# A change to a kernel

A Trainium2 kernel in raw Bass. Each change is traced through the code before it is run; then its result is given, and at the end why.

## The inputs

From the reference program:

~~~python
kernel_name = 'mk_xattn_ffn_d2_seqx_r4_353de1'
~~~

The reference program's inputs, by name, type and shape:

~~~text
x: float32 [8, 256, 512]
ctx_2048: float32 [8, 256, 512]
L0_xattn_theta_w: float32 [128, 256]
L0_xattn_theta_b: float32 [128]
L0_xattn_phi_w: float32 [128, 256]
L0_xattn_phi_b: float32 [128]
L0_xattn_g_w: float32 [128, 256]
L0_xattn_g_b: float32 [128]
L0_xattn_ln_gamma: float32 [128, 512]
L0_xattn_ln_beta: float32 [128, 512]
L0_xattn_out_w: float32 [256, 128]
L0_xattn_out_b: float32 [256]
L0_ffn_w_gating: float32 [2, 512, 2048]
L0_ffn_w_linear: float32 [2048, 512]
L1_xattn_gamma: float32 []
L1_ffn_gate_w: float32 [8, 512]
L1_ffn_gate_b: float32 [8]
L1_ffn_bias: float32 [8]
L1_ffn_w1: float32 [8, 352, 512]
L1_ffn_b1: float32 [8, 352]
L1_ffn_w2: float32 [8, 512, 352]
L1_ffn_b2: float32 [8, 512]
~~~

## The kernel

This version passes the check below. Parts that the changes do not touch are left out, as marked.

~~~python
import math
from contextlib import ExitStack
from dataclasses import dataclass
import concourse.bass as bass
from concourse import mybir
F32 = mybir.dt.float32
BF16 = mybir.dt.bfloat16
F8 = mybir.dt.float8e4
U32 = mybir.dt.uint32
ALU = mybir.AluOpType
ACT = mybir.ActivationFunctionType
AX = mybir.AxisListType
P = 128
# ... lines 14 to 18 left out
def wait(eng, sem, value):
    if isinstance(value, int) and value <= 0:
        return
    eng.wait_ge(sem, value)
def wait_apart(eng, *counts):
    for sem, value in counts:
        wait(eng, sem, value)
    eng.nop(nofuse=True)
class Room:
    def __init__(self, *areas):
        self.areas, self.at = areas, [0] * len(areas)
# ... lines 30 to 43 left out
class LastBatch:
    batches: int
    tensor: object
    output: object
    stored: object
    scalar: object
# ... lines 50 to 62 stand in the diff
    if True:
        def sb(name, shape, dt=F32):
            return early.take(shape, dt)
        def kept(name, shape, dt=F32):
            return late.take(shape, dt)
        def sem(name):
            return st.enter_context(nc.semaphore("l0_" + name))
# ... lines 70 to 85 left out
        negm = sb("negm", [P, TC])
# ... lines 87 to 89 left out
        ln_s, r0, sr, rs = (sb(n, [L, D]) for n in ("ln_s", "recip", "sr", "rs"))
        wo = kept("wo", [L, S])
# ... lines 92 to 100 left out
        R, ST, PV, SM = banks.R, banks.ST, banks.PV, banks.SM
        A = [banks.A[:, k, :] for k in range(2)]
        x_ok = [sem(f"x{k}") for k in range(3)]
# ... lines 104 to 111 left out
        ln_s_ok, r0_ok, sr_ok = sem("ln_s"), sem("r0"), sem("sr")
        a_ps, max_ok, mhi_ok, mlo_ok, mrow_ps, mrow_ok = (sem(n) for n in ("aps", "max", "mhi", "mlo", "mrps", "mrok"))
# ... lines 114 to 127 left out
        def _(sp):
            for c in range(DC):
                sp.dma_start(X[:, c, :], x_in[:, c, :]).then_inc(x_ok[0], 16)
            sp.dma_start(wt[:, 0], w["theta_w"].rearrange("(c p) l -> p c l", p=P)).then_inc(theta_in, 16)
            def load(i, par):
                wait(sp, theta_ps, i - 1)
                wait(sp, ctx_added, i - 1)
                sp.dma_start(ctxb[par][:, :, :], ctx_in[:, bass.ds(i * DC, DC), :]).then_inc(ctx_ok[par], 16)
# ... lines 136 to 138 left out
            for c, loaded in enumerate((ctx_first, ctx_ok[0])):
                sp.dma_start(ctxb[0][:, c, :], ctx_in[:, c, :]).then_inc(loaded, 16)
            for k, name in ((1, "phi_w"), (2, "g_w")):
                sp.dma_start(wt[:, k], w[name].rearrange("(c p) l -> p c l", p=P)).then_inc(w_in[k - 1], 16)
            sp.dma_start(X[:, DC:2 * DC, :], x_in[:, DC:2 * DC, :]).then_inc(x_ok[1], 16)
# ... lines 144 to 147 left out
            sp.dma_start(X[:, 2 * DC:B * DC, :], x_in[:, 2 * DC:B * DC, :]).then_inc(x_ok[2], 16)
# ... lines 149 to 151 left out
        def mean_of(pe, n):
            pe.wait_ge(taggr_ok, n)
            pe.wait_ge(sr_ok, n)
            pe.matmul(SM[:, 0:1], mean_f[:, :], tmv[:, 0:1], start=True, stop=True).then_inc(mean_ps, 1)
# ... lines 156 to 163 left out
        def sums_of(pe, i):
            pe.wait_ge(row_sum, i)
            pe.matmul(SM[:, :], ones_f[:, :], psa[:, :], start=True, stop=True).then_inc(sum_ps, 1)
        def variance_of(pe, n):
            pe.wait_ge(dev_ok, 3 * n)
            pe.matmul(SM[:, 1:2], mean_f[:, :], dev[:, 1:2], start=True, stop=True).then_inc(var_ps, 1)
        def out_of(pe, n, banks):
            pe.wait_ge(wo_in, 16)
            pe.wait_ge(h_ok, n)
            for o in range(2):
                wait(pe, res_ok, 2 * n - 2)
                pe.matmul(banks[o][:, :], wo[:, o * P:(o + 1) * P], h[:, :], start=True, stop=True).then_inc(out_ps, 1)
        @block.tensor
        def _(pe):
            def chunk_of_a(i, j):
                wait(pe, max_ok, TC * i + j - 1)
                pe.matmul(A[j % 2][:, :], theta_h[:, j * P:(j + 1) * P], phi_h[:, :], start=True, stop=True).then_inc(a_ps, 1)
# ... lines 181 to 188 left out
            def scores(i, c):
# ... lines 190 to 196 left out
                pe.matmul(ST[c % 2][:, :], ones_b[:, :], mrow[:, :], start=False, stop=True).then_inc(st_ps, 1)
            def step(i, par, half, now, back, back2, more):
                first = isinstance(i, int) and i == 0
# ... lines 200 to 255 left out
                if back2:
                    pe.wait_ge(max_ok, TC * i + TC)
# ... lines 258 to 298 left out
        def _(act):
# ... lines 300 to 303 left out
            act.wait_ge(x_ok[0], 16 * DC)
            act.dma_start(wo[:, :], w["out_w"]).then_inc(wo_in, 16)
            def high_x(i, par):
# ... lines 307 to 309 left out
                act.activation(xh[par][:, :, :], xln[:, :, :], ACT.Copy).then_inc(xh_ok, 1)
# ... lines 311 to 313 left out
            def step(i, par, half, now, back, back2, more):
# ... lines 315 to 321 left out
                act.activation(gx[:, :, :], R[0][:, :], ACT.Copy).then_inc(g_ok, 1)
                act.wait_ge(mrow_ps, i + 1)
                act.activation(mrow[0:2, :], R[1][0:2, :], ACT.Copy).then_inc(mrow_ok, 1)
                if back:
                    act.wait_ge(sum_ps, i)
                    act.activation(ln_s[:, :], SM[:, :], ACT.Ln).then_inc(ln_s_ok, 1)
                wait(act, row_sum, i)
                for c in range(TC):
                    act.wait_ge(st_ps, TC * i + c + 1)
                    act.activation(pt[:, c, :], ST[c % 2][:, :], ACT.Exp).then_inc(exp_ok, 1)
# ... lines 332 to 345 left out
            act.activation(ln_s[:, :], SM[:, :], ACT.Ln).then_inc(ln_s_ok, 1)
# ... lines 347 to 355 left out
        def deviations(dve, n):
            dve.wait_ge(mean_ps, n)
            dve.tensor_copy(mu[:, :], SM[:, 0:1]).then_inc(dev_ok, 1)
# ... lines 359 to 363 left out
        def variance(dve, n):
            dve.wait_ge(var_ps, n)
            dve.tensor_scalar(dev[:, 0:1], SM[:, 1:2], EPS, None, ALU.add).then_inc(var_ok, 1)
# ... lines 367 to 376 left out
        def normalized(dve, i):
            dve.wait_ge(r0_ok, i)
            dve.tensor_tensor(sr[:, :], SM[:, :], r0[:, :], ALU.mult).then_inc(sr_ok, 1)
# ... lines 380 to 400 left out
        def _(dve):
            dve.memset(ones_b[:, :], 1.0).then_inc(ones_ok, 1)
            def statistics(i):
                for c in range(DC):
                    if isinstance(i, int) and i == 0:
                        dve.wait_ge(x_ok[0], 16 * DC)
                    if isinstance(i, int) and i in (1, 2):
                        dve.wait_ge(x_ok[i], 16)
# ... lines 409 to 434 left out
            def step(i, par, half, now, back, back2, more):
# ... lines 436 to 441 left out
                for j in range(TC):
                    dve.wait_ge(a_ps, TC * i + j + 1)
                    dve.tensor_reduce(negm[:, j:j + 1], A[j % 2][:, :], AX.X, ALU.max, negate=True).then_inc(max_ok, 1)
                    if sooner and j == 1:
                        G.statistics(dve, X, 0, 0)
                dve.wait_ge(max_ok, TC * i + TC)
                wait(dve, mrow_ps, i)
                dve.tensor_copy(mhl[:, :, 0], negm[:, :]).then_inc(mhi_ok, 1)
                dve.wait_ge(mhi_ok, i + 1)
                dve.tensor_tensor(mhl[:, :, 1], negm[:, :], mhl[:, :, 0], ALU.subtract).then_inc(mlo_ok, 1)
# ... lines 452 to 504 left out
        def root_of(pool, n):
            pool.wait_ge(var_ok, n)
            pool.tensor_tensor(trs[:, :], dev[:, 0:1], neg_half[:, 0:1], ALU.pow).then_inc(trs_ok, 1)
        @block.gpsimd
        def _(pool):
            constants(pool)
            pool.memset(mrow[:, :], 0.0).then_inc(ones_ok, 2)
            def row_rstd(i):
                pool.wait_ge(veps_ok, i + 1)
                wait(pool, ln_ok, 2 * i)
                pool.tensor_tensor(rstd[:, :], veps[:, :], neg_half[:, 0:DC], ALU.pow).then_inc(rstd_ok, 1)
# ... lines 516 to 553 left out
class ExpertWeights:
    def __init__(self, sb, D, H, E):
        self.FC, self.HC, self.H, self.E, self.D = D // P, -(-H // P), H, E, D
        self.full = (self.HC - 1) * D
        self.rest = H - (self.HC - 1) * P + 1
        self.w1 = [sb(f"w1{n}", [P, E, self.FC * H], BF16) for n in ("h", "l")]
        self.w2 = [sb(f"w2{n}", [P, E, self.HC * D], BF16) for n in ("h", "l")]
class GroupOperands:
    G = 4
    def __init__(self, nc, st, banks, xb, ident_b, neg_half, D, HC):
        G, FC = self.G, D // P
        def sb(name, shape, dt=F32):
            return st.enter_context(nc.sbuf_tensor("f0_" + name, shape, dt))
        def sem(name):
            return st.enter_context(nc.semaphore("f0_" + name))
        self.HC, self.ident_b, self.neg_half = HC, ident_b, neg_half
        self.st6 = sb("st6", [P, G, 6])
        self.mv = sb("mv", [P, G, 2])
        self.veps = sb("veps", [P, G])
        self.rstd = sb("rstd", [P, G])
        self.x8 = sb("x8", [P, G, D], F8)
        self.xb = xb
        self.xt8 = sb("xt8", [P, FC, G * P], F8)
        self.TP = [banks.A[:, k, :].bitcast(BF16).rearrange("p (f t) -> p f t", f=2) for k in range(2)]
        self.stat_ok, self.aggr_ok, self.veps_ok, self.rstd_ok, self.x8_ok, self.xb_ok = (
            sem(n) for n in ("stat", "aggr", "veps", "rstd", "x8", "xb"))
        self.turned_ps, self.xt_ok, self.up_ps = sem("turned"), sem("xt"), sem("ups")
# ... lines 581 to 599 left out
    def power(self, pool, g):
        pool.wait_ge(self.veps_ok, g + 1)
        wait(pool, self.x8_ok, g * self.G)
        pool.tensor_tensor(self.rstd[:, :], self.veps[:, :], self.neg_half[:, 0:self.G], ALU.pow).then_inc(self.rstd_ok, 1)
# ... lines 604 to 612 left out
    def spread(self, act, g):
        for k in range(2):
            act.wait_ge(self.turned_ps, 2 * g + k + 1)
            wait(act, self.up_ps, g * self.HC)
            act.activation(self.xt8[:, 2 * k:2 * k + 2, :], self.TP[k][:, :, :], ACT.Copy, saturate=False).then_inc(self.xt_ok, 1)
def gated_ffn(nc, block, banks, ops, last, st, X, wg8, wl8, w8_ok, fill, fill_spare, F, ctx_in, ident_f, neg_half, EW, w1, w2, w2b, D, HID, NT):
    FC = D // P
    HC = HID // P
    G = ops.G
    NG = NT // G
    TOK = G * P
    if True:
        def sb(name, shape, dt=F32):
            return st.enter_context(nc.sbuf_tensor("f0_" + name, shape, dt))
        def sem(name):
            return st.enter_context(nc.semaphore("f0_" + name))
# ... lines 629 to 633 left out
        stage1 = sb("stage1", [P, EW.FC * EW.H])
        stage2 = sb("stage2", [P, EW.HC * D])
        xt8, xt_ok, up_ps = ops.xt8, ops.xt_ok, ops.up_ps
        TPF, GP, UP, YP = banks.A, banks.ST, banks.R, [banks.PV, banks.SM]
        gate_ps, gate_ok, up_ok = (sem(n) for n in ("gps", "gate", "up"))
# ... lines 639 to 641 left out
        def _(sp):
            for e in range(EW.E):
                if e == EW.E - 1:
                    F.load_keys(sp, ctx_in, 0)
# ... lines 646 to 648 left out
                sp.dma_start(stage2[:, 0:EW.full], w2[e]).then_inc(s2_in, 16)
                for rows in (slice(0, EW.rest - 1), slice(EW.rest - 1, EW.rest)):
                    sp.dma_start(stage2[rows, EW.full:EW.full + D], w2b[e, rows]).then_inc(s2_in, 16)
# ... lines 652 to 655 left out
            F.load_stack(sp, 0, F.stack, F.parts, F.stack_ok)
            F.load_keys(sp, ctx_in, 1)
            sp.wait_ge(F.mrow_ok, 1)
            F.place_rows(sp, F.stack, F.mrow, F.row_in)
        def groups(eng, group):
# ... lines 661 to 667 stand in the diff
            def first_maxima(k):
                j, half = k // 2, k % 2
# ... lines 670 to 679 stand in the diff
                pe.matmul(TPF[0:F.HU * F.TC, 0, 0:P], F.negm[:, :, :].rearrange("p h j -> p (h j)"), ident_f[:, :],
                          start=True, stop=True).then_inc(F.rows_ps, 1)
            def group(g, more):
# ... lines 683 to 685 left out
                for m in range(HC):
                    for side, bank, read, made in ((0, GP, gate_ok, gate_ps), (1, UP, up_ok, up_ps)):
# ... lines 688 to 694 left out
                if more:
                    ops.turn(pe, g + 1)
                for r in range(G):
                    for m in range(HC):
                        if not more and r * HC + m in MAXIMA_AT:
                            first_maxima(MAXIMA_AT.index(r * HC + m))
                        if not more and r * HC + m == ROWS_AT:
# ... lines 702 to 714 left out
        def _(act):
            def group(g, more):
                for m in range(HC):
                    act.wait_ge(gate_ps, g * HC + m + 1)
                    wait(act, prod_ok, g * HC + m - 1)
                    act.activation(gate[m % 2][:, :], GP[m % 2][:, :], ACT.Gelu_apprx_tanh).then_inc(gate_ok, 1)
                    act.wait_ge(up_ps, g * HC + m + 1)
                    act.activation(up[m % 2][:, :], UP[m % 2][:, :], ACT.Copy).then_inc(up_ok, 1)
                    if g == 0:
                        last.scalar(act, m)
                    if not more and m == HC // 4:
                        F.high_keys(act, F.parts, 0)
                    if not more and m == HC // 2:
                        F.high_queries(act, F.parts, 0)
                if more:
                    ops.spread(act, g + 1)
# ... lines 731 to 739 stand in the diff
                    if g == 0 and r == 0:
                        last.scalar(act, HC)
            groups(act, group)
        @block.vector
        def _(dve):
            def split(e, part):
                full, rest = slice(0, EW.full), slice(EW.full, EW.full + D)
                if part == 0:
                    dve.wait_ge(s1_in, 16 * e + 16)
                    dve.tensor_copy(EW.w1[0][:, e, :], stage1[:, :]).then_inc(hi_ok, 1)
                if part == 1:
                    dve.wait_ge(hi_ok, 3 * e + 1)
                    dve.tensor_tensor(EW.w1[1][:, e, :], stage1[:, :], EW.w1[0][:, e, :], ALU.subtract).then_inc(lo1_ok, 1)
                for n, (rows, cols) in enumerate(((P, full), (EW.rest, rest))):
                    if part == 2 + 2 * n:
                        dve.wait_ge(s2_in, 48 * e + 48)
                        dve.tensor_copy(EW.w2[0][0:rows, e, cols], stage2[0:rows, cols]).then_inc(hi_ok, 1)
                    if part == 3 + 2 * n:
                        dve.wait_ge(hi_ok, 3 * e + 2 + n)
                        dve.tensor_tensor(EW.w2[1][0:rows, e, cols], stage2[0:rows, cols], EW.w2[0][0:rows, e, cols], ALU.subtract)\
                            .then_inc(lo2_ok, 1)
            LATE = (1, 2, 3, 4, 5, 6, 9, 10, 12, 13, 14, 15)
            def group(g, more):
                wait(dve, y_ps, g * G)
                for m in range(HC):
                    dve.wait_ge(gate_ok, g * HC + m + 1)
# ... lines 766 to 771 left out
                    if more:
# ... lines 773 to 784 left out
                    if more and HC - 6 <= m:
                        split(2 * g, m - (HC - 6))
                    if not more and m in LATE:
                        split(2 * g + LATE.index(m) // 6, LATE.index(m) % 6)
                    if not more and m == 0:
                        F.statistics(dve, X, 0)
                    if not more and m == 7:
                        F.queries(dve, X, 0)
                    if not more and m == 11:
                        F.statistics(dve, X, 1)
                dve.wait_ge(h8_ok, g * HC + HC)
                if more:
                    for part in range(6):
                        split(2 * g + 1, part)
                    if g == 0:
                        last.vector(dve, HC)
# ... lines 801 to 810 stand in the diff
        def _(pool):
            def group(g, more):
                if g == 0:
                    last.gpsimd(pool, last.batches - 1)
                if more:
# ... lines 816 to 818 left out
                if not more:
                    pool.wait_ge(res_ok, g * G)
                    pool.memset(F.stack[F.M0:F.M0 + 1, 0, :, :], 1.0).then_inc(F.set_ok, 1)
                    pool.wait_ge(F.set_ok, 1)
                    F.power(pool, neg_half, 0)
                    F.low_keys(pool, F.parts, 0)
# ... lines 825 to 830 stand in the diff
            groups(pool, group)
    return range(ops.stat_ok.num, lo2_ok.num + 1)
class FirstUnit:
    def __init__(self, nc, st, D, DH):
        HU, TC = P // DH, D // P
        def sb(name, shape, dt=F32):
            return st.enter_context(nc.sbuf_tensor("h_" + name, shape, dt))
        def sem(name):
            return st.enter_context(nc.semaphore("h_" + name))
        self.HU, self.TC, self.DH, self.M0 = HU, TC, DH, 3 * DH
        self.stack = sb("stack", [P, 2, HU, D], BF16)
        self.wide = sb("wide", [P, 6 * D])
        parts = [self.wide[:, 2 * k * D:2 * (k + 1) * D].bitcast(BF16).rearrange("p (n d) -> p n d", d=D) for k in range(2)]
        self.parts, self.parts1 = parts
        self.kf, self.qf = self.wide[:, 4 * D:5 * D], self.wide[:, 5 * D:6 * D]
        self.st6, self.mv, self.veps, self.rstd = sb("st6", [P, 6]), sb("mv", [P, 2]), sb("veps", [P, 1]), sb("rstd", [P, 1])
        self.negm = sb("negm", [P, HU, TC])
        self.mrow = sb("mrow", [HU * TC, P], BF16)
        self.kf_ok, self.stack_ok, self.row_in, self.set_ok = sem("kf"), sem("stack0"), sem("row0"), sem("set")
        self.stat_ok, self.aggr_ok, self.veps_ok, self.rstd_ok, self.qf_ok = (sem(n) for n in ("stat", "aggr", "veps", "rstd", "qf"))
        self.kh_ok, self.kl_ok, self.qh_ok, self.ql_ok = (sem(n) for n in ("kh", "kl", "qh", "ql"))
        self.a_ps, self.max_ok, self.rows_ps, self.mrow_ok = (sem(n) for n in ("aps", "max", "rows", "mrow"))
    def load_keys(self, sp, ctx_in, u):
        wait(sp, self.kl_ok, u)
        sp.dma_start(self.kf[:, :], ctx_in[:, u, :]).then_inc(self.kf_ok, 16)
    def load_stack(self, sp, u, stack, parts, stack_ok):
        for h in range(self.HU):
            of_head = slice(self.DH * h, self.DH * h + self.DH)
            for r, (keys, queries) in enumerate(((0, 2), (1, 2), (0, 3))):
                sp.dma_start(stack[self.DH * r:self.DH * r + self.DH, :, h, :], parts[of_head, keys:queries + 1:queries - keys, :])\
# ... lines 861 to 870 left out
    def queries(self, dve, X, u):
        dve.wait_ge(self.rstd_ok, u + 1)
        wait(dve, self.ql_ok, u)
        dve.tensor_scalar(self.qf[:, :], X[:, u, :], self.mv[:, 0:1], self.rstd[:, :], ALU.subtract, ALU.mult).then_inc(self.qf_ok, 1)
    def power(self, pool, neg_half, u):
        pool.wait_ge(self.veps_ok, u + 1)
        wait(pool, self.qf_ok, u)
        pool.tensor_tensor(self.rstd[:, :], self.veps[:, :], neg_half[:, 0:1], ALU.pow).then_inc(self.rstd_ok, 1)
    def high_keys(self, act, parts, u):
        act.wait_ge(self.kf_ok, 16 * u + 16)
        act.activation(parts[:, 0, :], self.kf[:, :], ACT.Copy).then_inc(self.kh_ok, 1)
    def high_queries(self, act, parts, u):
        act.wait_ge(self.qf_ok, u + 1)
        act.activation(parts[:, 2, :], self.qf[:, :], ACT.Copy).then_inc(self.qh_ok, 1)
    def low_keys(self, pool, parts, u):
        pool.wait_ge(self.kh_ok, u + 1)
        pool.tensor_tensor(parts[:, 1, :], self.kf[:, :], parts[:, 0, :], ALU.subtract).then_inc(self.kl_ok, 1)
    def low_queries(self, pool, parts, u):
        pool.wait_ge(self.qh_ok, u + 1)
        pool.tensor_tensor(parts[:, 3, :], self.qf[:, :], parts[:, 2, :], ALU.subtract).then_inc(self.ql_ok, 1)
class FirstTiles:
    AHEAD = 4
    TAGS = 8
    def __init__(self, nc, st, F, R, D, H, E):
        self.R = R
        self.room = st.enter_context(nc.sbuf_tensor("t_room", [P, 8 * D], F32))
        self.b1s = F.wide[:, 0:E * H].rearrange("p (e h) -> p e h", e=E)
        tiles = F.stack[:, :, :, :].rearrange("p a h d -> p (a h d)").rearrange("p (k c t) -> p k c t", k=self.AHEAD, t=P)
        self.xt = [tiles[:, k] for k in range(self.AHEAD)]
        self.tags = [st.enter_context(nc.sbuf_tensor(f"t_tag{k}", [P, R.tag], F32)) for k in range(self.TAGS)]
        self.b1_in = st.enter_context(nc.semaphore("t_b1"))
        self.xt_in = [st.enter_context(nc.semaphore(f"t_xt{k}")) for k in range(self.AHEAD)]
        self.tag_in = [st.enter_context(nc.semaphore(f"t_tag{k}")) for k in range(self.TAGS)]
    def load_tile(self, sp, slots_x, row, i):
        D = self.R.tag_at
        sp.dma_start_transpose(self.xt[i % self.AHEAD], slots_x[bass.ds(row, P), 0:D].bitcast(BF16)).then_inc(self.xt_in[i % self.AHEAD], 16)
    def load_tag(self, sp, slots_x, row, i):
        D = self.R.tag_at
        sp.dma_start(self.tags[i % self.TAGS][:, :], slots_x[bass.ds(row, P), D:D + self.R.tag]).then_inc(self.tag_in[i % self.TAGS], 16)
    def row_of(self, sp, slots_x, i):
        return sp.value_load(self.R.row[0:1, i:i + 1], min_val=0, max_val=slots_x.shape[0] - P)
class ExpertTiles:
    YS = 8
    def __init__(self, nc, st, R, T, EW, ident_b, TILES, rooms):
        def sem(name):
            return st.enter_context(nc.semaphore("ex_" + name))
        self.R, self.T, self.TILES, self.ident_b = R, T, TILES, ident_b
        self.D, self.E, self.H, self.FC, self.HC = EW.D, EW.E, EW.H, EW.FC, EW.HC
        self.HL = self.H - (self.HC - 1) * P
        self.HW = self.HC * P
        self.w1, self.w2 = EW.w1, EW.w2
        self.pre, self.hf, self.hh, self.hl, self.ht, self.y = (rooms[n] for n in ("pre", "hf", "hh", "hl", "ht", "y"))
        self.HP, self.HT, self.YP = (rooms[n] for n in ("HP", "HT", "YP"))
        self.edge_ok = sem("edge")
        self.added = [sem("added0"), sem("added1")]
        self.h_ps, self.pre_ok, self.hf_ok, self.hh_ok, self.hl_ok, self.ht_ps, self.ht_ok, self.y_ps, self.y_ok = (
            sem(n) for n in ("hps", "pre", "hf", "hh", "hl", "htps", "ht", "yps", "y"))
# ... lines 928 to 931 left out
    def load(self, sp, slots_x, i):
        T = self.T
        row = T.row_of(sp, slots_x, i)
        wait(sp, self.h_ps, i - T.AHEAD + 1)
# ... lines 936 to 939 left out
    def hidden(self, pe, i):
        T = self.T
        e = self.expert(pe, i)
        pe.wait_ge(T.xt_in[i % T.AHEAD], 16 * (i // T.AHEAD + 1))
# ... lines 944 to 970 left out
    def silu(self, act, i):
# ... lines 972 to 978 left out
        act.activation(self.hh[i % 2][:, 0:self.H], self.hf[i % 2][:, :], ACT.Copy).then_inc(self.hh_ok, 1)
# ... lines 980 to 983 left out
    def edges(self, dve):
        for parts, one in ((self.hh, 1.0), (self.hl, 0.0)):
            for b in parts:
                dve.memset(b[:, self.H:self.H + 1], one).then_inc(self.edge_ok, 1)
                dve.memset(b[:, self.H + 1:self.HW], 0.0).then_inc(self.edge_ok, 1)
    def bias(self, dve, i):
# ... lines 990 to 992 left out
        if i == 0:
            dve.wait_ge(self.T.b1_in, 16)
        dve.tensor_tensor(self.pre[i % 2][:, None, :], self.HP[i % 2][:, None, 0:self.H], self.T.b1s[:, bass.ds(e, 1), :], ALU.add)\
# ... lines 996 to 1000 left out
    def weighted(self, dve, i):
        T = self.T
        e = self.expert(dve, i)
        dve.wait_ge(self.y_ps, i + 1)
        dve.wait_ge(T.tag_in[i % T.TAGS], 16 * (i // T.TAGS + 1))
        if i >= self.YS:
            self.landed(dve, i - self.YS)
        dve.tensor_scalar(self.y[i % self.YS][:, :], self.YP[i % 2][:, :], T.tags[i % T.TAGS][:, bass.ds(e + 1, 1)], None, ALU.mult)\
            .then_inc(self.y_ok, 1)
    def add(self, pool, out, i):
        T = self.T
        before = pool.value_load(self.R.ready[0:1, i:i + 1], min_val=16, max_val=16 * self.TILES) if i >= 3 else None
        pool.wait_ge(T.tag_in[i % T.TAGS], 16 * (i // T.TAGS + 1))
# ... lines 1014 to 1021 left out
        pool.indirect_dma_start(out=out, out_offset=bass.IndirectOffsetOnAxis(ap=T.tags[i % T.TAGS][:, 0:1].bitcast(U32), axis=0),
                                in_=self.y[i % self.YS][:, :], in_offset=None, compute_op=ALU.add).then_inc(self.added[i % 2], 16)
class Routing:
    def __init__(self, slot, expert, row, ready, capacity, D, E):
        self.slot, self.expert, self.row, self.ready, self.capacity = slot, expert, row, ready, capacity
# ... lines 1027 to 1033 stand in the diff
    NU = X.shape[1]
    STEPS = HU * TC
    CYCLES = STEPS // 2
    SCALE = float(DH) ** -0.5
    M0 = 3 * DH
    RING = 2
    KEPT = 8
    EARLY = 2
    ROWS_AT = 12
# ... lines 1043 to 1050 left out
    for u in range(NU):
        for s in range(STEPS):
            if s == ROWS_AT:
# ... lines 1054 to 1073 left out
    st = ExitStack()
    with st:
        def sb(name, shape, dt=F32):
            return st.enter_context(nc.sbuf_tensor("l1_" + name, shape, dt))
        def ps(name, shape, dt=F32):
            return st.enter_context(nc.psum_tensor("l1_" + name, shape, dt))
        def sem(name):
            return st.enter_context(nc.semaphore("l1_" + name))
# ... lines 1082 to 1084 left out
        parts = [F.parts, F.parts1]
        kh, kl, qh, ql = ([p[:, n] for p in parts] for n in range(4))
        negm = [F.negm, sb("negm1", [P, HU, TC])]
        mrow = [F.mrow, sb("mrow1", [HU * TC, P], BF16)]
        PT = [[T.room[:, (HU * r + h) * D:(HU * r + h + 1) * D] for h in range(HU)] for r in range(RING)]
        pvs = [sb(f"pvs{k}", [P, D]) for k in range(2)]
        sums, r0, sr = (sb(n, [P, D]) for n in ("sums", "r0", "sr"))
# ... lines 1092 to 1100 left out
        which, which_f = sb("which", [P, 4, 8], U32), sb("which_f", [P, NU, 2])
# ... lines 1102 to 1105 left out
        before, ones_b = sb("before", [P, P], BF16), sb("ones_b", [P, P], BF16)
# ... lines 1107 to 1113 left out
        expert_f, skip_f, row_f = sb("expert_f", [P, TILES]), sb("skip_f", [P, TILES]), sb("row_f", [P, TILES])
        parity = sb("parity", [P, TILES + 1])
        turn_at = sb("turn_at", [P, TILES])
        gate_parts = [sb(f"weight{k}", [P, 4, E]) for k in range(2)]
        den = sb("den", [P, 4, 1])
# ... lines 1119 to 1125 stand in the diff
        H, HW = b1.shape[1] // E, EW.HC * P
        passed, skipped = (T.room[:, 2 * D + k * TILES * E:2 * D + (k + 1) * TILES * E].rearrange("p (t e) -> p t e", e=E) for k in range(2))
        last_stack = stack[1][:, :, :, :].rearrange("p a h d -> p (a h d)")
        first_room = T.room[:, 0:2 * D].bitcast(BF16)
# ... lines 1130 to 1133 left out
        tiles = ExpertTiles(nc, st, R, T, EW, ident_b, TILES, {
# ... lines 1135 to 1139 left out
            "y": [T.room[:, (4 + k) * D:(5 + k) * D] for k in range(4)] + [pvs[0], pvs[1], sums, r0],
            "HP": [A[0][:, k, :] for k in range(2)],
            "HT": [four(A[1][:, k, 0:HW].bitcast(BF16)) for k in range(2)],
            "YP": [PV, SM]})
# ... lines 1144 to 1148 left out
        a_ps, max_ok = F.a_ps, F.max_ok
        b_ps, b_ok = sem("bps"), sem("bok")
        pv_ps, sum_ps, pv_ok, sums_ok = (sem(n) for n in ("pvps", "sumps", "pv", "sums"))
        ln_ok, r0_ok, sr_ok, vr_ok, ng_ok = (sem(n) for n in ("ln", "r0", "sr", "vr", "ng"))
        tx_ok, res_ok = sem("tx"), sem("res")
        w_in, const_ok, start_ok = sem("w"), sem("const"), sem("start")
        rstat_ok, raggr_ok, rveps_ok, rrstd_ok, xn_ok = (sem(n) for n in ("rstat", "raggr", "rveps", "rrstd", "xn"))
# ... lines 1156 to 1163 stand in the diff
        def _(sp):
            sp.sem_clear(spent)
            sp.dma_start(gam[:, :], gamma_in.to_broadcast([P, 1])).then_inc(gam_ok, 16)
            def load_stack(u):
# ... lines 1168 to 1171 left out
                F.load_stack(sp, u, stack[u % 2], parts[u % 2], stack_ok[u % 2])
            def load_values(u):
                wait(sp, pv_ps, TC * (u - 1))
                sp.dma_start(VT[u % 2][:, :, :], ctxt_in[:, u * TC:u * TC + TC, :]).then_inc(vt_ok[u % 2], 16)
# ... lines 1176 to 1178 left out
            def store_rows(j):
                sp.wait_ge(res_ok, j + 1)
                sp.dma_start(out_rows[:, j, :], X[:, j, :]).then_inc(copied[j // SOONER], 16)
            load_values(0)
            F.load_keys(sp, ctx_in, 2)
# ... lines 1184 to 1186 left out
            F.load_keys(sp, ctx_in, 3)
            sp.dma_start(gw[:, :, :], gate_w.rearrange("(c p) e -> p c e", p=P)).then_inc(w_in, 16)
            sp.dma_start(gb[:, 0, :], gate_b.to_broadcast([P, E])).then_inc(w_in, 16)
            sp.dma_start(gb[:, 1, :], gate_bias.to_broadcast([P, E])).then_inc(w_in, 16)
            for u in range(NU):
# ... lines 1192 to 1195 left out
                if u == NU - 1:
# ... lines 1197 to 1199 left out
                    sp.dma_start(T.b1s[:, :, :], b1.to_broadcast([P, E * H]).rearrange("p (e h) -> p e h", e=E)).then_inc(T.b1_in, 16)
                if u + 4 < NU:
                    F.load_keys(sp, ctx_in, u + 4)
# ... lines 1203 to 1221 left out
        def _(pe):
            def a_quad(u, j):
# ... lines 1224 to 1226 left out
                for h in range(HU):
                    if h % 2 == 0:
                        wait(pe, max_ok, 2 * (TC * u + j) + h // 2 - 1)
                    of_head = slice(DH * h, DH * h + DH)
# ... lines 1231 to 1234 left out
            def rows(u, t):
                pe.wait_ge(max_ok, 2 * TC * (u + 1))
# ... lines 1237 to 1268 left out
            def turn_rows(j):
# ... lines 1270 to 1272 left out
                for f in range(FC):
                    mm = pe.transpose(B[t % 2][:, f * P:(f + 1) * P], xn[:, f * P:(f + 1) * P], ident_f[:, :])
# ... lines 1275 to 1283 left out
            def product(u, c):
# ... lines 1285 to 1287 left out
                pe.wait_ge(b_ok, done("scores", u, HU * c + HU - 1))
                for h in range(HU):
                    cols = slice(DH * h, DH * h + DH)
                    mm = pe.matmul(PV[cols, :], VT[u % 2][:, c, cols], weights_at(u, c, h)[:, :], start=c == 0, stop=c == TC - 1)
# ... lines 1292 to 1297 stand in the diff
                    mm = pe.matmul(SM[cols, :], ones_f[:, 0:DH], weights_at(u, c, h)[:, :], start=c == 0, stop=c == TC - 1)
                mm.then_inc(sum_ps, 1)
            for u in range(NU):
                if u < 2:
# ... lines 1302 to 1305 left out
                for i in range(CYCLES):
# ... lines 1307 to 1311 left out
                    if i == ROWS_AT // 2 - 1:
# ... lines 1313 to 1363 left out
        def _(act):
# ... lines 1365 to 1395 left out
            def turned_out(j):
# ... lines 1397 to 1400 left out
                act.activation(xt[:, :, :], B[t % 2][:, :], ACT.Copy).then_inc(b_ok, 1)
            def high_rows(j):
                act.wait_ge(xn_ok, j + 1)
                wait(act, sent[j % KEPT], 32 * (j // KEPT))
                act.activation(kept[j % KEPT][:, 0:D], xn[:, :], ACT.Copy).then_inc(hi_ok, 1)
# ... lines 1406 to 1410 left out
            def result(u):
# ... lines 1412 to 1414 left out
                act.activation(pvs[u % 2][:, :], PV[:, :], ACT.Identity, scale=neg_gam[:, 0:1]).then_inc(pv_ok, 1)
            def totals(u):
                act.wait_ge(sum_ps, TC * u + TC)
                wait(act, sr_ok, u)
                act.activation(sums[:, :], SM[:, :], ACT.Copy).then_inc(sums_ok, 1)
# ... lines 1420 to 1423 left out
            def first_reciprocals(u):
                act.wait_ge(ln_ok, u + 1)
                act.activation(r0[:, :], r0[:, :], ACT.Exp, scale=-1.0).then_inc(r0_ok, 1)
# ... lines 1427 to 1434 stand in the diff
                    weights(u, 2 * i + 1)
                    if i == ROWS_AT // 2 - 1:
                        mix_out(u)
                    if u:
# ... lines 1439 to 1488 left out
        def _(dve):
            def maxima(u, j):
                if j == 0 and u >= 3:
                    dve.wait_ge(b_ok, done("rows", u - 2))
                for half in range(2):
                    dve.wait_ge(a_ps, 2 * (TC * u + j) + half + 1)
                    dve.tensor_reduce(negm[u % 2][:, 2 * half:2 * half + 2, j], A[half][:, :, :], AX.X, ALU.max, negate=True)\
                        .then_inc(max_ok, 1)
# ... lines 1497 to 1547 left out
            def gates(n):
# ... lines 1549 to 1564 left out
                for lo, hi in ((0, turn_of_ring), (turn_of_ring, N)):
                    if lo < hi:
                        first = js[lo] % KEPT
# ... lines 1568 to 1606 left out
            def meeting_table(lo, hi, gone_by, left_out):
                N = hi - lo
                first = max(lo, 1)
# ... lines 1610 to 1648 left out
            def last_table():
                fill_table(SOON, TILES, passed[:, 0:TILES - SOON, :], skipped[:, 0:TILES - SOON, :], shift, early[:, 0:1])
# ... lines 1651 to 1664 left out
            F.queries(dve, X, 2)
            for u in range(NU):
# ... lines 1667 to 1683 left out
                if u == NU - 1:
                    first_table()
                if u >= 2:
                    normal_rows(u - 2)
# ... lines 1688 to 1693 stand in the diff
                    maxima(u + 2, 0)
                if u:
                    normalise(u - 1)
                if u + 2 < NU:
                    maxima(u + 2, 1)
                if u + 3 < NU:
                    F.queries(dve, X, u + 3)
# ... lines 1701 to 1768 left out
        def _(pool):
            def keys(u):
                if u >= 2:
                    pool.wait_ge(kf_ok, 16 * u + 16)
                    pool.wait_ge(a_ps, 2 * TC * (u - 1))
                    pool.wait_ge(stack_ok[u % 2], STACKED * (u // 2))
                    pool.tensor_copy(kh[u % 2][:, :], kf[:, :]).then_inc(kh_ok, 1)
                F.low_keys(pool, parts[u % 2], u)
            def queries(u):
                if u >= 2:
                    pool.wait_ge(qf_ok, u + 1)
                    pool.tensor_copy(qh[u % 2][:, :], qf[:, :]).then_inc(qh_ok, 1)
                F.low_queries(pool, parts[u % 2], u)
            def with_reciprocals(u):
# ... lines 1783 to 1785 left out
                pool.tensor_tensor(sr[:, :], sums[:, :], r0[:, :], ALU.mult).then_inc(sr_ok, 1)
# ... lines 1787 to 1791 left out
            def row_power(j):
                pool.wait_ge(rveps_ok, j + 1)
                wait(pool, xn_ok, j)
                pool.tensor_tensor(rrstd[:, :], rveps[:, :], neg_half[:, 0:1], ALU.pow).then_inc(rrstd_ok, 1)
# ... lines 1796 to 1799 left out
            def scatter(n, j, k):
# ... lines 1801 to 1804 left out
                pool.indirect_dma_start(out=slots_x, out_offset=bass.IndirectOffsetOnAxis(ap=R.slot[:, j, k:k + 1], axis=0),
# ... lines 1806 to 1810 left out
            sent_in = {8: (None, (0, 0)), 9: ((0, 1),), 10: ((0, 2),), 11: ((0, 3),), 12: (None, (1, 4), (1, 5)), 13: ((1, 6), (1, 7)),
                       14: (None, (2, 8), (2, 9))}
            def between(u, part):
                if u in sent_in:
# ... lines 1815 to 1824 stand in the diff
            pool.memset(ones_b[:, :], 1.0).then_inc(const_ok, 1)
            pool.memset(tri[:, :, :], 1.0).then_inc(const_ok, 1)
            pool.iota(numbers[:, :], pattern=[[1, 64]], base=0, channel_multiplier=0,
                      allow_small_or_imprecise_dtypes=True).then_inc(const_ok, 1)
            for b in rows_kept:
                pool.memset(b[:, R.tag_at:R.width], 0.0).then_inc(const_ok, 1)
            pool.memset(early[:, E:E + 1], 0.0).then_inc(const_ok, 1)
            pool.iota(parity[:, :], pattern=[[16, (TILES + 1) // 2], [0, 2]], base=0, channel_multiplier=0,
# ... lines 1833 to 1838 left out
            for u in range(NU):
                if u >= 2:
                    add(u - 2)
                if u + 2 < NU:
                    queries(u + 2)
                if u == 8:
                    pool.wait_ge(cleared, CLEARS)
# ... lines 1846 to 1848 left out
                if u + 3 < NU and u != 1:
                    keys(u + 3)
# ... lines 1851 to 1853 left out
                if u == 1:
                    keys(u + 3)
                if u + 3 < NU:
                    F.power(pool, neg_half, u + 3)
# ... lines 1858 to 1866 left out
            pool.wait_ge(copied[0], 16 * SOONER)
# ... lines 1868 to 1876 left out
            for i in range(3, TILES):
                if i == SOON:
                    pool.wait_ge(copied[1], 16 * (NU - SOONER))
# ... lines 1880 to 1883 left out
def program(nc, t, out):
    B, S, D = t["x"].shape
    L = t["out_w"].shape[0]
    NT = B * S // P
    with ExitStack() as st:
        def sb(name, shape, dt=F32):
            return st.enter_context(nc.sbuf_tensor(name, shape, dt))
        X = sb("X", [P, NT, D])
        ident_b = sb("ident_b", [P, P], BF16)
        ident_f = sb("ident_f", [P, P])
        ones_f = sb("ones_f", [P, P])
        mean_f = sb("mean_f", [P, P])
        neg_half = sb("neg_half", [P, 16])
        HID = t["w_linear"].shape[0]
        E = t["w1"].shape[0]
        H = t["b1"].shape[1] // E
        TILES = 2 * NT + E - 1
        CAP = NT * P
        R = Routing(sb("slot", [P, NT, 2], U32), sb("expert", [P, TILES], U32), sb("row", [P, TILES], U32), sb("ready", [P, TILES], U32),
                    CAP, D, E)
        SLOTS = E * CAP + E * P - P
        SPARE = E - 1
        assert E == NB and (FILL * (NB - 1) + REST * NB) * P == E * CAP
        slots_x = nc.dram_tensor("slots_x", [SLOTS, R.width], F32).ap()
        cleared = st.enter_context(nc.semaphore("cleared"))
        copied = [st.enter_context(nc.semaphore(f"copied{k}")) for k in range(2)]
        f8 = ExitStack()
        wg8 = f8.enter_context(nc.sbuf_tensor("wg8", [P, D // P, 2 * HID], F8, side="right"))
        empty = f8.enter_context(nc.sbuf_tensor("empty", [P, 2, R.width], F32, side="right"))
        wl8 = f8.enter_context(nc.sbuf_tensor("wl8", [P, HID // P, D], F8, side="right"))
        w8_ok = st.enter_context(nc.semaphore("w8_ok"))
        ctxt_rows = t["ctx_t"].rearrange("u (c p) r -> p (u c) r", p=P)
        x_rows = t["x"].rearrange("b (c p) d -> p (b c) d", p=P)
        ctx_rows = t["ctx"].rearrange("b (c p) d -> p (b c) d", p=P)
        zeroed = st.enter_context(nc.semaphore("zeroed"))
        const_ok = st.enter_context(nc.semaphore("const_ok"))
        def constants(pool):
            pool.memset(ident_b[:, :], 0.0).then_inc(zeroed, 1)
            pool.memset(ident_f[:, :], 0.0).then_inc(zeroed, 1)
            pool.memset(ones_f[:, :], 1.0).then_inc(const_ok, 1)
            pool.memset(mean_f[:, :], 1.0 / P).then_inc(const_ok, 1)
            pool.memset(neg_half[:, :], -0.5).then_inc(const_ok, 1)
            pool.wait_ge(zeroed, 2)
            for m in (ident_b, ident_f):
# ... lines 1928 to 1935 left out
        def fill(sp, first, tiles):
            part = slots_x[bass.ds(first * P, tiles * P), :].rearrange("(i p) d -> p i d", p=P)
            sp.dma_start(part, empty[:, 0:1, :].to_broadcast(part.shape)).then_inc(cleared, 16)
        def fill_spare(sp):
            part = slots_x[E * CAP:SLOTS, :].rearrange("(i p) d -> p i d", p=P)
            for k in range(2):
                of_kind = part[:, k:SPARE:2, :]
                sp.dma_start(of_kind, empty[:, 1 - k:2 - k, :].to_broadcast(of_kind.shape)).then_inc(cleared, 16)
# ... lines 1944 to 1946 left out
        EW = ExpertWeights(sb, D, H, E)
        first = ExitStack()
        F = FirstUnit(nc, first, D, 32)
# ... lines 1950 to 1956 stand in the diff
                                       load_ffn, fill, constants, const_ok, B, S, D, L, two)
        spent = gated_ffn(nc, block, banks, ops, last, two, X, wg8, wl8, w8_ok, fill, fill_spare, F, ctx_rows, ident_f, neg_half, EW, t["w1"], t["w2"], t["w2b"], D, HID, NT)
# ... lines 1959 to 1965 stand in the diff
    import numpy as np
    a = {k: np.asarray(v) for k, v in inputs.items()}
    L0, F0, L1 = "L0_xattn_", "L0_ffn_", "L1_ffn_"
    E, H, D = a[L1 + "w1"].shape
    full = (H - 1) // 128 * 128
    w1, w2 = (a[L1 + n].transpose(0, 2, 1) for n in ("w1", "w2"))
    laid = {
        "x": a["x"], "ctx": a["ctx_2048"], "ctx_t": a["ctx_2048"].reshape(-1, 128, a["x"].shape[2]).transpose(0, 2, 1),
        "theta_w": a[L0 + "theta_w"].T, "phi_w": a[L0 + "phi_w"].T, "g_w": a[L0 + "g_w"].T, "out_w": a[L0 + "out_w"].T,
        "theta_b": a[L0 + "theta_b"][:, None], "phi_b": a[L0 + "phi_b"][:, None], "g_b": a[L0 + "g_b"][:, None],
        "out_b": a[L0 + "out_b"].reshape(2, -1).T,
        "ln_gamma": a[L0 + "ln_gamma"], "ln_beta": a[L0 + "ln_beta"],
        "w_gating": a[F0 + "w_gating"].transpose(1, 0, 2).reshape(-1, 128, 2 * a[F0 + "w_gating"].shape[2]).transpose(1, 0, 2), "w_linear": a[F0 + "w_linear"],
        "attn_gamma": a["L1_xattn_gamma"].reshape(1, 1),
        "gate_w": a[L1 + "gate_w"].T, "gate_b": a[L1 + "gate_b"].reshape(1, -1), "gate_bias": a[L1 + "bias"].reshape(1, -1),
        "w1": w1.reshape(E, D // 128, 128, H).transpose(0, 2, 1, 3).reshape(E, 128, -1), "b1": a[L1 + "b1"].reshape(1, -1),
# ... lines 1982 to 1999 left out
~~~

## The check

Each version is built for the chip and then run in the instruction-level simulator with its race detector on. The run must end, and the outputs must be finite and agree with the reference within bounds. A version can fail by a data race, a semaphore race, a deadlock, NaN or inf, wrong values, a read of memory that it has not written, or a refusal by the build. The simulator fills memory that was never written with NaN and refuses most reads of bytes that still belong to an earlier tile.

## Change 1, to the kernel above

~~~diff
--- before.py
+++ after.py
@@ -50,13 +50,14 @@
     vector: object
     gpsimd: object
 class Banks:
-    def __init__(self, nc, st, D):
+    def __init__(self, nc, st, D, SM):
         def ps(name, shape):
             return st.enter_context(nc.psum_tensor("ps_" + name, shape, F32))
         self.R = [ps(f"r{k}", [P, D]) for k in range(2)]
         self.A = ps("a", [P, 2, D])
-        self.ST = [ps(f"st{k}", [P, D]) for k in range(2)]
-        self.PV, self.SM = ps("pv", [P, D]), ps("sm", [P, D])
+        self.S = ps("st", [P, 2, D])
+        self.ST = [self.S[:, k, :] for k in range(2)]
+        self.PV, self.SM = ps("pv", [P, D]), SM
 def latent_attention(nc, block, banks, G, late, early, X, ident_b, ones_f, mean_f, neg_half, x_in, ctx_in, w, load_ffn, fill, constants, const_ok, B, S, D, L, st):
     DC = S // P
     TC = D // P
@@ -661,7 +662,8 @@
             for g in range(NG - 1):
                 group(g, True)
             group(NG - 1, False)
-        MAXIMA_AT, ROWS_AT = (2, 16, 22, 29, 35, 42, 48, 55), 62
+        MAXIMA_AT, ROWS_AT = (1, 6, 11, 16, 21, 26, 31, 36), 46
+        pairs = [banks.A, banks.S]
         assert len(MAXIMA_AT) == 2 * F.TC
         @block.tensor
         def _(pe):
@@ -670,10 +672,12 @@
                 if k == 0:
                     pe.wait_ge(F.kh_ok, 1)
                     pe.wait_ge(F.qh_ok, 1)
-                wait(pe, F.max_ok, k)
+                if k == 1:
+                    pe.wait_ge(gate_ok, NG * HC)
+                wait(pe, F.max_ok, k - 1)
                 for n in range(2):
                     of_head = slice(F.DH * (2 * half + n), F.DH * (2 * half + n) + F.DH)
-                    mm = pe.matmul(TPF[:, n, :], F.parts[of_head, 2, j * P:(j + 1) * P], F.parts[of_head, 0, :], start=True, stop=True)
+                    mm = pe.matmul(pairs[k % 2][:, n, :], F.parts[of_head, 2, j * P:(j + 1) * P], F.parts[of_head, 0, :], start=True, stop=True)
                 mm.then_inc(F.a_ps, 1)
             def first_rows():
                 pe.wait_ge(F.max_ok, 2 * F.TC)
@@ -731,9 +735,13 @@
                 if not more:
                     act.preload_act_table_set("natural_log_exp_and_others")
                 for r in range(G):
-                    if not more and r == G - 1:
+                    if not more and r == 2:
+                        F.high_keys(act, F.parts1, 1)
                         act.wait_ge(F.rows_ps, 1)
                         act.activation(F.mrow[:, :], TPF[0:F.HU * F.TC, 0, 0:P], ACT.Copy).then_inc(F.mrow_ok, 1)
+                    if not more and r == G - 1:
+                        F.high_queries(act, F.parts1, 1)
+                        break
                     act.wait_ge(y_ps, g * G + r + 1)
                     wait(act, res_ok, g * G + r - 1)
                     act.activation(y[r % 2][:, :], YP[r % 2][:, :], ACT.Copy).then_inc(y_ok, 1)
@@ -801,10 +809,9 @@
                 else:
                     for k in range(2 * F.TC):
                         dve.wait_ge(F.a_ps, k + 1)
-                        dve.tensor_reduce(F.negm[:, 2 * (k % 2):2 * (k % 2) + 2, k // 2], TPF[:, :, :], AX.X, ALU.max, negate=True)\
+                        dve.tensor_reduce(F.negm[:, 2 * (k % 2):2 * (k % 2) + 2, k // 2], pairs[k % 2][:, :, :], AX.X, ALU.max, negate=True)\
                             .then_inc(F.max_ok, 1)
-                        if k == 1:
-                            F.queries(dve, X, 1)
+                    F.queries(dve, X, 1)
             assert 2 * NG == EW.E and HC == 16 and len(LATE) == 12
             groups(dve, group)
         @block.gpsimd
@@ -825,6 +832,11 @@
                     F.low_queries(pool, F.parts, 0)
                     F.power(pool, neg_half, 1)
                 for r in range(G):
+                    if not more and r == 2:
+                        F.low_keys(pool, F.parts1, 1)
+                    if not more and r == G - 1:
+                        F.low_queries(pool, F.parts1, 1)
+                        break
                     pool.wait_ge(y_ok, g * G + r + 1)
                     xr = X[:, bass.ds(g * G + r, 1), :]
                     pool.tensor_tensor(xr, xr, y[r % 2][:, :], ALU.add).then_inc(res_ok, 1)
@@ -1027,7 +1039,7 @@
         self.tag = 1 + E
         self.tag_at = D
         self.width = D + 16
-def head_attention(nc, spent, F, T, X, R, ident_f, ones_f, neg_half, ctx_in, ctxt_in, gamma_in, b1, gate_w, gate_b, gate_bias, slots_x, cleared, out, out_rows, copied, EW, ident_b, D, DH, E, TILES):
+def head_attention(nc, spent, F, T, SM, X, R, ident_f, ones_f, neg_half, ctx_in, ctxt_in, gamma_in, b1, gate_w, gate_b, gate_bias, slots_x, cleared, out, out_rows, copied, EW, ident_b, D, DH, E, TILES):
     HU = P // DH
     TC = D // P
     FC = D // P
@@ -1119,7 +1131,7 @@
         leads = [sb(f"lead{k}", [P, 4, 1]) for k in range(2)]
         A = [ps(f"a{k}", [P, 2, D]) for k in range(2)]
         B = [ps(f"b{k}", [P, D]) for k in range(2)]
-        PV, SM = ps("pv", [P, D]), ps("sm", [P, D])
+        PV = ps("pv", [P, D])
         spare = mine[:, :, :, :].rearrange("p a b e -> p (a b e)")
         first_row, last_row, ext_step = spare[:, 0:E + 1], spare[:, 16:16 + E + 1], spare[:, 32:32 + E]
         first_slot, last_slot, apart = spare[:, 40:40 + E], spare[:, 48:48 + E], spare[:, 56:57]
@@ -1156,8 +1168,10 @@
         hi_ok, lo_ok, both_ok, slots_ok, step_ok = (sem(n) for n in ("hi", "lo", "both", "slots", "step"))
         over_ok, apart_ok, weight_ok, tag_ok, gates_ok, table_ok = sem("over"), sem("apart"), sem("weight"), sem("tag"), sem("gates"), sem("table")
         ready_ok = sem("ready")
+        carried_ok, x_ok = sem("carried"), sem("x")
         sent = [sem(f"sent{k}") for k in range(KEPT)]
         block = st.enter_context(nc.Block(no_gpsimd_drain=True))
+        carried = sr[:, 0:D // 2].bitcast(BF16)
         def weights_at(u, c, h):
             return PT[(TC * u + c) % RING][h]
         @block.sync
@@ -1292,6 +1306,7 @@
                 mm.then_inc(pv_ps, 1)
             def row_sums(u, c):
                 if c == 0:
+                    pe.wait_ge(carried_ok, 1)
                     wait(pe, sums_ok, u)
                 for h in range(HU):
                     cols = slice(DH * h, DH * h + DH)
@@ -1427,8 +1442,7 @@
             def turned_hidden(i):
                 ht, from_ps = tiles.turned(act, i)
                 act.activation(ht, from_ps, ACT.Copy).then_inc(tiles.ht_ok, 1)
-            F.high_keys(act, parts[1], 1)
-            F.high_queries(act, parts[1], 1)
+            act.activation(carried[:, :], SM[:, :], ACT.Copy).then_inc(carried_ok, 1)
             for u in range(NU):
                 for i in range(CYCLES):
                     weights(u, 2 * i)
@@ -1688,6 +1702,8 @@
                 if u == NU - 1:
                     first_ends()
                     meeting_table(0, SOON, soon_passed, soon_skipped)
+                if u + 3 == NU - 1:
+                    dve.wait_ge(x_ok, 1)
                 if u + 3 < NU:
                     F.statistics(dve, X, u + 3)
                 if u + 2 < NU:
@@ -1815,10 +1831,10 @@
                     if part < len(sent_in[u]) and sent_in[u][part] is not None:
                         for k in range(2):
                             scatter(*sent_in[u][part], k)
-            keys(1)
-            queries(1)
             F.power(pool, neg_half, 2)
             pool.wait_ge(F.rstd_ok, 3)
+            pool.wait_ge(carried_ok, 1)
+            pool.tensor_tensor(X[:, NU - 1, :], X[:, NU - 1, :], carried[:, :], ALU.add).then_inc(x_ok, 1)
             pool.memset(stack[1][M0:M0 + 1, 0, :, :], 1.0).then_inc(set_ok, 1)
             pool.wait_ge(set_ok, 2)
             keys(2)
@@ -1950,7 +1966,8 @@
         late = Room(EW.w1[0][:, 2:E, :].rearrange("p e k -> p (e k)").bitcast(F32))
         early = Room(*(part[:, :, :].rearrange("p e k -> p (e k)").bitcast(F32) for part in (EW.w1[1], EW.w2[0], EW.w2[1])))
         two = ExitStack()
-        banks = Banks(nc, two, D)
+        SM = first.enter_context(nc.psum_tensor("ps_sm", [P, D], F32))
+        banks = Banks(nc, two, D, SM)
         ops = GroupOperands(nc, two, banks, F.parts1, ident_b, neg_half, D, HID // P)
         block = two.enter_context(nc.Block())
         last = latent_attention(nc, block, banks, ops, late, early, X, ident_b, ones_f, mean_f, neg_half, x_rows, ctx_rows, t,
@@ -1959,7 +1976,7 @@
         two.close()
         f8.close()
         T = FirstTiles(nc, first, F, R, D, H, E)
-        head_attention(nc, spent, F, T, X, R, ident_f, ones_f, neg_half, ctx_rows, ctxt_rows, t["attn_gamma"], t["b1"], t["gate_w"], t["gate_b"], t["gate_bias"],
+        head_attention(nc, spent, F, T, SM, X, R, ident_f, ones_f, neg_half, ctx_rows, ctxt_rows, t["attn_gamma"], t["b1"], t["gate_w"], t["gate_b"], t["gate_bias"],
                        slots_x, cleared, out, out[0:NT * P, :].rearrange("(j p) d -> p j d", p=P), copied, EW, ident_b, D, 32, E, TILES)
         first.close()
 def lay_out(inputs):
~~~

### Trace

1. The hunks in order.
 - `Banks`: SM is passed in, and `S` [P,2,D] replaces the two ST tensors, with `ST` as its slices.
 - FFN constants: MAXIMA_AT becomes 1..36, ROWS_AT becomes 46, and `pairs=[A,S]` is added.
 - `first_maxima`: targets `pairs[k%2]`, adds a `gate_ok` wait at k=1, and waits `max_ok` k-1.
 - ScalarE: at r=2 of the last group `high_keys(parts1,1)` precedes the mrow copy. At r=3 `high_queries` runs, then `break`.
 - VectorE: reduces from `pairs`; `queries(1)` follows all maxima.
 - GpSimd: `low_keys(parts1,1)` at r=2, `low_queries` at r=3, then `break`.
 - Head: SM is passed in. New are `carried_ok`, `x_ok` and `carried`, which lies over half of `sr`. `row_sums` waits `carried_ok`. ScalarE copies SM to `carried`, and Pool adds it to X[:,15]. VectorE waits `x_ok` before statistics of tile 15. Old `keys(1)`, `queries(1)` and their ScalarE halves leave.
 - Program: `ps_sm` is allocated on `first`.

2. PSUM space with D=512. First phase: SM 1, R 2, A 2, S 2, PV 1, which is 8 banks. Head: SM 1 held, A 2x2=4, B 2, PV 1, again 8. SM is entered on `first` before anything on `two`, so closing `two` leaves it intact. Each D row of S is 2 KiB, one bank per slice.

3. Maxima banks. k=0 writes A, whose last transposed contents were read in `spread` before the group's operands were complete. k=1 writes S, the GP banks; their reader is the ScalarE Gelu. `pe.wait_ge(gate_ok, NG * HC)` covers all 16 reads of the last group. k=2 waits `max_ok`>=1 (A read), k=3 waits 2 (S read), k=7 waits 6. Rows use A bank 0 after `max_ok` 8. Within one k, heads n=0 and 1 are different row tiles but land in different banks. Every bank's next write follows a VectorE read of the earlier one, which answers the row-tile hazard.

4. Could the earlier positions deadlock? k=2 now sits at index 11, inside r=0, before `y_ps` of r=0. VectorE reaches its reduces after the m loop, the splits and `h8_ok`. Those need gates, stage DMAs and Pool's `power(0)`, and Pool's wait there is `res_ok` g*G, from the previous group. Nothing printed on that path needs the current r=0 result. The k=1 gate wait needs ScalarE to finish its m loop: `high_keys` at m=4 and `high_queries` at m=8 wait for `kf_ok` 16 and `qf_ok` 1, both upstream of y. ScalarE at r=2 waits `rows_ps`. PE issues rows at 46, in r=2, m=14, and y banks 0 and 1 were drained at r=0 and 1. No cycle appears.

5. `high_keys(1)` waits `kf_ok` 32. `load_keys(1)` waits `kl_ok` 1 and sits on SP before `mrow_ok` is awaited, so it does not depend on ScalarE's mrow copy. `queries(1)` waits `rstd_ok` 2 and `ql_ok` 1, which Pool supplies before its r loop. Then `qf_ok` 2, `qh_ok` 2 and `ql_ok` 2 follow in a chain. Pool's r=2 `low_keys` waits `kh_ok` 2, which ScalarE gives before it needs any further Pool result.

6. parts1 is also `ops.xb`. Do the writes at r=2 meet a late PE read? `spread` for the last group waited `turned_ps` on the same engine before that group began, and no later turn occurs (`if more`). Pool's parts1 writes are behind `kh_ok` and `qh_ok`. The reuse is ordered.

7. The break. Row tile r=3 of the last group has y in YP[1], which is SM. X[:,15] keeps the residual without y. ScalarE reads SM in the next block. `y_ps` of that matmul has no waiter now, so the block boundary must order it. The old code already handed X[:,15] from Pool's last `res_ok` add across that boundary with no printed wait.

8. The head's count of F semaphores. `kl_ok` and `ql_ok` are already 2 on entry, so `load_keys(2)` and `queries(2)` pass. `F.power(2)` waits `veps_ok` 3 and `qf_ok` 2. Units 0 and 1 of parts are complete for stacking. F precedes `ops`, so its semaphores lie below the cleared range.

9. `carried`: 256 fp32 columns of `sr` bitcast to 512 bf16, matching SM's width. ScalarE writes it, Pool waits `carried_ok` and reads; Pool's later `with_reciprocals` writes `sr` on the same partitions and so the same cores, and behind Pool's wait for `set_ok` 2, which is raised after the add. Operands are SBUF only, legal for GpSimd. SM is overwritten first by `row_sums(0,0)`, which waits `carried_ok`.

10. X[:,15] consumers: `F.statistics(u+3)` at u=12 waits `x_ok`; `queries(15)` is later on VectorE; Pool's `add(15)` is later on Pool. Rounding y to bf16 is no new cost: the old code's `y` is BF16 too, copied from the same SM before Pool's add.

11. Semaphore clear. `sp.sem_clear(spent)` runs at head start over ops..lo2, whose numbers may be reused by `carried_ok`. ScalarE increments `carried_ok` before any printed wait on an SP event, and Pool waits for it before `keys(2)` (`kf_ok` 48, issued after the clear). Can the increment race the clear? In the old code ScalarE's prologue waits were `kf_ok` 32 and `qf_ok` 2, neither ordered after the clear. Its next step, `weights(0,0)`, must use head semaphores, so some ordering in lines 1365 to 1395, or distinct numbers, already protects ScalarE. Whether that ordering stands ahead of the new copy or only inside `weights` is in left-out lines, as is the use of `start_ok`. This stays open.

12. Weighing. Banks, counts and reuse close on printed lines. The riskiest new access is ScalarE's read of SM at head start: SM is held by `first`, and `pe.wait_ge(carried_ok, 1)` closes its overwrite. The remaining exposure is a semaphore race of `carried_ok` with the clear, possible but not shown. The forecast is a pass, with moderate confidence.

Verdict before the run: it passes the check (chance of passing: 64 in 100).

### Result

The version failed with a semaphore race.

~~~text
SemaphoreRace: Activation (I-11326) increments semaphore 192:l1_carried from 0 to 1 but is not ordered after SP (I-4015), which cleared it: on hardware the increment may land before that and be discarded.
~~~

## Trying a fix

Step 11 left open this race: Activation's I-11326 raises `carried_ok` (192) unordered after SP's I-4015, `sem_clear(spent)`. `F.kf_ok` at 48 counts a load issued after the clear. Activation needs that wait; so does Pool, which otherwise waits for `carried_ok` and increments `x_ok` before `keys(2)` supplies it.

~~~diff
--- before.py
+++ after.py
@@ -1443,4 +1443,5 @@
                 ht, from_ps = tiles.turned(act, i)
                 act.activation(ht, from_ps, ACT.Copy).then_inc(tiles.ht_ok, 1)
+            act.wait_ge(F.kf_ok, 48)
             act.activation(carried[:, :], SM[:, :], ACT.Copy).then_inc(carried_ok, 1)
             for u in range(NU):
@@ -1834,4 +1835,5 @@
             F.power(pool, neg_half, 2)
             pool.wait_ge(F.rstd_ok, 3)
+            pool.wait_ge(F.kf_ok, 48)
             pool.wait_ge(carried_ok, 1)
             pool.tensor_tensor(X[:, NU - 1, :], X[:, NU - 1, :], carried[:, :], ALU.add).then_inc(x_ok, 1)
~~~

`F.kf_ok` lies below the cleared range, and `load_keys(2)` follows the clear on SP, so both engines get the missing order. That load needs only `kl_ok` 2, already reached, so no cycle appears. The increment to 64 waits for `kl_ok` 3, which follows the load counted to 48. A hidden second fault in left-out lines, or in the value of tile 15, is the remaining risk. Chance of passing: 85 in 100.

The patched version failed with a data race.

~~~text
RaceCondition: Serialization hazard (Pool instruction with Q7 core 6 writing SBUF partitions 96-111 then Pool instruction with Q7 core 0 writing SBUF partitions 96-111): the earlier instruction is Pool instruction #98 and engine Pool is only synchronized with Pool instructions through #97 when the current instruction issues; two Q7 cores both reading, or both writing, the same 16 SBUF partitions at the same time can corrupt data and hang the Pool engine (seen on trn2 hardware). Make the Pool engine wait for the earlier instruction's completion before it issues the current one.
Earlier instruction:
I-15408 :  PL TensorTensor wait:S[l1_carried]>=1 out=[dt.float32@X_set+7680:[[8192, 128], [1, 512]]] in=[dt.float32@X_set+7680:[[8192, 128], [1, 512]], dt.bfloat16@l1_sr_set:[[1024, 128], [1, 512]]] op=AluOpType.add  update:S[l1_x]++1
Current instruction:
[cut]
~~~

### A second try, on top of the first

The run no longer reports the clear race, so the first cause stood and this fault was behind it. I-15408, Pool #98, is the new add into `X[:, NU - 1, :]`, 128 partitions from 0: core 6 writes 96-111. The current instruction is cut; by the code it is the memset of `stack[1][M0:M0 + 1, 0, :, :]`. M0 is 3 * 32 = 96, and cores are counted from the start partition, so core 0 serves 96-111 there. `pool.wait_ge(F.rstd_ok, 3)` used to complete Pool's last instruction before that memset; the change put the add behind it, unawaited. Pool has to wait for `x_ok` 1 between the two. After the memset, `set_ok` 2 already guards. The FFN's memset into `F.stack` stands behind `res_ok` of the previous group's adds.

~~~diff
--- before.py
+++ after.py
@@ -1838,4 +1838,5 @@
             pool.wait_ge(carried_ok, 1)
             pool.tensor_tensor(X[:, NU - 1, :], X[:, NU - 1, :], carried[:, :], ALU.add).then_inc(x_ok, 1)
+            pool.wait_ge(x_ok, 1)
             pool.memset(stack[1][M0:M0 + 1, 0, :, :], 1.0).then_inc(set_ok, 1)
             pool.wait_ge(set_ok, 2)
~~~

The add raises `x_ok` on completion, so the memset can issue only after core 6 has finished with partitions 96-111. The wait needs nothing beyond `carried_ok`, which Pool has already awaited, and stands after the `F.kf_ok` gate, so it brings neither a deadlock nor a stale count. VectorE's wait for the same count is unaffected. What remains is a fault in later code that the stopped run never reached, or wrong values. Chance of passing: 84 in 100.

The patched version passed the check.

The pass confirms both orders: increments of `carried_ok` and `x_ok` behind the clear, the memset behind the add. It cures both faults (the patched version was not run on a chip). ScalarE's copy now waits for a load's data, which is more than the order after the clear that it needs. Pool's own wait for `F.kf_ok` 48 also keeps its wait for `carried_ok` from passing on a count left in that number before the clear.

## Why change 1 failed

An increment that is to survive the clear of its semaphore must be ordered after it; the first message gives the rule. Before the change the ScalarE and Pool prologues incremented only `F`'s semaphores up to `keys(2)`, and these lie outside `spent`.

The second rule is in the second message and in the Trainium skill's page "GPSIMD Engine Reference": Pool instructions in sequence are no barrier between Q7 cores. Step 9 noted the same cores for `sr`; what orders that pair is Pool's wait for `set_ok` 2, which is raised after the add.

A chip could be harmed, since its engines run unsynchronized. A discarded increment can leave `pe.wait_ge(carried_ok, 1)` or Pool's same wait unmet, a hang (not run). The overlap of the two cores can corrupt data and hang Pool, as the message says.

The trace in hindsight. Step 11 found the exact pair: the clear over reused numbers and an increment made "before any printed wait on an SP event". It then supposed that "some ordering in lines 1365 to 1395, or distinct numbers, already protects ScalarE". Step 12 ranked ScalarE's read of SM as the riskiest new access and forecast a pass; that ranking was wrong.

The removed prologue, `F.high_keys(act, parts[1], 1)` and `F.high_queries(act, parts[1], 1)`, increments `kh_ok` and `qh_ok`, which belong to `F`. It needed no ordering after the clear and is no evidence of any. The copy stands ahead of `weights`, so a wait inside `weights` could not cover it. Step 11 compared the old prologue's waits and never its increments, and left out `x_ok`. Step 8 had already noted that `F`'s semaphores lie below the cleared range.

The trace missed the second fault altogether. Step 9 compared the add with Pool's later `with_reciprocals`, through `sr`, but not with the very next Pool instruction, a memset that starts at partition `M0`. The patched version needed both orders to pass.

To carry over. When a change adds an increment near the start of a block in which another engine clears reused semaphores, check whether the new semaphore's number falls in the cleared range and whether a wait ahead of the increment depends on something issued after the clear. Check the same for each wait on the new semaphore, which could otherwise pass on the old count. Semaphores that the replaced instructions used may have been safe only because they lay outside that range. When a Pool instruction is inserted, compare its start partition with those of its neighbours, and check that a completion wait still stands between instructions whose cores differ on the same partitions.
